# A change to a kernel

A Trainium2 kernel in raw Bass. Each change is traced through the code before it is run; then its result is given, and at the end why.

## The inputs

From the reference program:

~~~python
kernel_name = 'mk_flamingo_gated_d1_seqx_r8_7cd998'
~~~

The reference program's inputs, by name, type and shape:

~~~text
x: float32 [32, 56, 128]
ctx_1024: float32 [32, 1500, 128]
g_xattn: float32 [1]
g_ffn: float32 [1]
L0_xattn_qkv_w: float32 [384, 128]
L0_xattn_qkv_b: float32 [384]
L0_xattn_sa_out_w: float32 [128, 128]
L0_xattn_sa_out_b: float32 [128]
L0_xattn_in_proj_w: float32 [384, 128]
L0_xattn_in_proj_b: float32 [384]
L0_xattn_mha_out_w: float32 [128, 128]
L0_xattn_mha_out_b: float32 [128]
L0_xattn_lin1_w: float32 [512, 128]
L0_xattn_lin1_b: float32 [512]
L0_xattn_lin2_w: float32 [128, 512]
L0_xattn_lin2_b: float32 [128]
L0_xattn_ln1_g: float32 [128]
L0_xattn_ln1_b: float32 [128]
L0_xattn_ln2_g: float32 [128]
L0_xattn_ln2_b: float32 [128]
L0_xattn_ln3_g: float32 [128]
L0_xattn_ln3_b: float32 [128]
L0_ffn_router_w: float32 [4, 128, 4]
L0_ffn_router_b: float32 [4, 4]
L0_ffn_ln_g: float32 [4, 4, 128]
L0_ffn_ln_b: float32 [4, 4, 128]
L0_ffn_w1: float32 [4, 4, 128, 512]
L0_ffn_b1: float32 [4, 4, 512]
L0_ffn_w2: float32 [4, 4, 512, 128]
L0_ffn_b2: float32 [4, 4, 128]
~~~

## The kernel

This version passes the check below. Parts that the changes do not touch are left out, as marked.

~~~python
import concourse.bass as bass
from concourse import mybir
from contextlib import ExitStack
B, NQ, NKEY, C = 32, 56, 1500, 128
HEADS, HD = 8, 16
FF = 512
LAYERS, EXPERTS = 4, 4
TOK = B * NQ
P = 128
TP = PAIR = 2 * NQ
TILES = TOK // TP
KT, KP = 12, 125
QW = HEADS * NQ
STRIPS, SR = 4, 32
GROUPS, GT = 3, 4
KW = NKEY // GROUPS
CB = 8
CW = CB * NQ
CHUNKS = TOK // CW
CT = CW // TP
FT = FF // P
MS = 64.0
SQUARES = 9
COLUMNS = 10 + FT + LAYERS * EXPERTS
ROWS = 3 * P + LAYERS * EXPERTS + 2
EPS = 1e-5
WS = 64.0
def flamingo_block(nc, x, ctx_t, squares, columns, rows, dense, moe_columns, w1, w2, b2, out):
    f32, f16 = mybir.dt.float32, mybir.dt.float16
    ALU, ACT, AX = mybir.AluOpType, mybir.ActivationFunctionType, mybir.AxisListType
    add, sub, mul = ALU.add, ALU.subtract, ALU.mult
    es = ExitStack()
    with es:
        def sb(name, shape, dt=f32):
            return es.enter_context(nc.sbuf_tensor(name, shape, dt))
        def sem(name):
            return es.enter_context(nc.semaphore(name))
# ... lines 38 to 74 left out
        def early(words, dt=f32):
            v = q_region[:, at[0]:at[0] + words]
            at[0] += words
            return v if dt is f32 else v.bitcast(dt)
        k32 = [early(NKEY + 4) for i in range(2)]
        k16 = [early((NKEY + 4) // 2, f16) for i in range(2)]
        v_own = [early(KT * 2 * P).rearrange("p (t h w) -> p t h w", t=KT, h=HEADS) for i in range(2)]
        probs = [early(GT * QW).rearrange("p (s n) -> p s n", s=STRIPS) for i in range(2)]
        t32 = [sb(f"t32_{i}", [P, NKEY]) for i in range(2)]
        t_hi = [sb(f"t_hi{i}", [P, NKEY], f16) for i in range(2)]
        t_gate = sb("t_gate", [P, 1])
        t_lo = [sb(f"t_lo{i}", [P, NKEY], f16) for i in range(2)]
        qo = sb("qo", [P, B, PAIR])
        q16 = [sb(f"q16_{i}", [P, PAIR], f16) for i in range(2)]
        q32 = [sb(f"q32_{i}", [P, PAIR]) for i in range(2)]
        part_max = sb("part_max", [P, STRIPS, GROUPS])
        neg_max = sb("neg_max", [P, STRIPS])
        neg16 = sb("neg16", [P, STRIPS], f16)
        ident16 = sb("ident16", [P, P], f16)
        shift16 = [sb(f"shift16_{i}", [P, PAIR], f16) for i in range(2)]
        o_raw = sb("o_raw", [P, PAIR])
        sums = sb("sums", [P, PAIR])
        inverse = sb("inverse", [P, PAIR])
        w1_raw = sb("w1_raw", [P, EXPERTS, FF])
        w2_raw = sb("w2_raw", [P, EXPERTS * FT, P])
        def region(chunk, words, dt=f32, at=0):
            v = q_region[:, chunk * CB * QW + at:chunk * CB * QW + at + words]
            return v if dt is f32 else v.bitcast(dt)
        EW, HW = EXPERTS * FF // 2, FT * CW
# ... lines 104 to 128 left out
        psum = es.enter_context(nc.psum_tensor("psum", [P, 8, 512], f32))
        bank = [psum[:, i, :] for i in range(8)]
# ... lines 131 to 141 left out
        k_mm, k_done, k16_done, v_mm, v_done = (sem(n) for n in ("k_mm", "k_done", "k16_done", "v_mm", "v_done"))
        max_mm, max_read, neg_found, neg_ready, shift_mm, shift_ready = (
            sem(n) for n in ("max_mm", "max_read", "neg_found", "neg_ready", "shift_mm", "shift_ready"))
# ... lines 145 to 160 left out
        LN_IN, LN_ONE, LN_TWO, LN_THREE, LN_OUTER = range(5)
        LN_SLOT = (0, 1, 0, 1, 2)
        BR = 32
        def chunk(c):
            return slice(CT * c, CT * (c + 1)) if is_int(c) else bass.ds(c * CT, CT)
        def tiles_of(bank_i):
            return bank[bank_i][0:TP, :].rearrange("p (t c) -> p t c", t=CT)
        def units_before(l, g, e):
            return g * EXPERTS + (CHUNKS * EXPERTS * l + e)
# ... lines 170 to 177 left out
        def chained(engine, s, base):
            done = [0]
            def link(ins):
                done[0] += 1
                ins.then_inc(s, 1)
                engine.wait_ge(s, base + done[0])
            return link
        def router_terms(m):
            slot = m % 4
            return e_stds[0:TP, slot, :], lg_biases[0:TP, slot, :, :]
        def routed(m):
            return lg_two[:, m % 2], best_two[:, m % 2], second_two[:, m % 2]
        def follower(l, g):
            if is_int(g, 0):
                return CHUNKS * l + CHUNKS - 1, l, CHUNKS - 1
            if l == LAYERS - 1:
                return None
            return g + (CHUNKS * (l + 1) - 1), l + 1, g - 1
        def late(l, g):
            if l == 0 and g < 2:
                return None
            if is_int(g, 0):
                return follower(l - 1, CHUNKS - 1)
            return follower(l, g - 1)
        def settled(l, g):
            m = CHUNKS * l + g + 1
            return None if m == CHUNKS * LAYERS else (m, m % CHUNKS)
        block = es.enter_context(nc.Block())
        def seq_pairs(engine, step):
            step(0, 0)
            step(1, 1)
# ... lines 209 to 212 left out
            step(B - 1, 1)
        def asked(b):
            c, part = divmod(b - (CB + 1), CB)
            return (c, part) if 0 <= c < CHUNKS - 1 else (None, None)
        ASK_BANK, LAST_BANK = 4, 7
        def dense_bank(c, q):
            return q % 2 if c else (5, 6, 7, 0)[q]
        def dense_back(c):
            return 4 + c % 2
        def is_int(b, v=None):
            return type(b) is int and (v is None or b == v)
        def one(v, b):
            return v[:, b, :] if is_int(b) else v[:, bass.ds(b, 1), :].rearrange("p o w -> p (o w)")
        K_BANKS, V_BANKS, SHIFT_BANK = (7, 7, 6), (7, 7, 7), 5
        M_BANKS = (5, 6) * 6
        MAXES = STRIPS * GROUPS
        PAIRS = MAXES // 2
        @block.sync
        def _(sp):
            x_v = x.rearrange("(t p) c -> p t c", p=TP)
            for c in range(CHUNKS):
                sp.dma_start(x_tm[0:TP, chunk(c), :], x_v[:, chunk(c), :]).then_inc(x_loaded[c], 16)
            for b in range(2):
                sp.dma_start(t32[b][:], ctx_t[b]).then_inc(t_loaded[b], 16)
            sp.dma_start(dense_s[:], dense).then_inc(w_loaded, 16)
            sp.dma_start(moe_columns_s[:], moe_columns).then_inc(moe_loaded, 16)
            sp.dma_start(w1_raw[:], w1[0]).then_inc(w1_loaded, 16)
            sp.dma_start(w2_raw[:], w2[0]).then_inc(w2_loaded, 16)
            for l in range(LAYERS):
                sp.wait_ge(b2_cleared, l + 1)
                for row in (0, BR):
                    sp.dma_start(b2_raw[l][row:row + 1, :], b2[l:l + 1, :]).then_inc(b2_loaded, 16)
            def load_t(b, par):
                sp.wait_ge(t_split, b - 1)
                sp.dma_start(t32[par][:], ctx_t[b] if is_int(b) else ctx_t[bass.ds(b, 1), :, :].rearrange("o p n -> (o p) n")).then_inc(t_loaded[par], 16)
            with sp.Fori(1, B // 2) as i:
                for par in range(2):
                    load_t(i * 2 + par, par)
            for l in range(1, LAYERS):
                sp.wait_ge(w_split, 2 * EXPERTS * l - EXPERTS)
                sp.dma_start(w1_raw[:], w1[l]).then_inc(w1_loaded, 16)
                sp.wait_ge(w_split, 2 * EXPERTS * l)
                sp.dma_start(w2_raw[:], w2[l]).then_inc(w2_loaded, 16)
            out_v = out.rearrange("(t p) c -> p t c", p=TP)
            for g in range(CHUNKS):
                sp.wait_ge(out_ready, g + 1)
                sp.dma_start(out_v[:, chunk(g), :], x_tm[0:TP, chunk(g), :]).then_inc(out_stored, 16)
            sp.wait_ge(out_stored, 16 * CHUNKS)
        @block.gpsimd
        def _(pool):
            steps = [0]
            def step(ins):
                steps[0] += 1
                ins.then_inc(pool_step, 1)
                pool.wait_ge(pool_step, steps[0])
# ... lines 268 to 270 left out
            nc.gpsimd.memset(ones32[:], 1.0).then_inc(consts_made, 1)
            nc.gpsimd.memset(scale_h[:], MS / SR).then_inc(consts_made, 1)
            nc.gpsimd.memset(ones_w[:], 1.0).then_inc(consts_made, 1)
            nc.gpsimd.tensor_copy(ident16[:, :], ident[:, :]).then_inc(consts_made, 1)
            for i in range(2):
                nc.gpsimd.memset(v_own[i][0:KP, :, :, HD:SR], 1.0).then_inc(consts_made, 1)
            for l in range(LAYERS):
                nc.gpsimd.memset(b2_raw[l][:, :], 0.0).then_inc(b2_cleared, 1)
# ... lines 279 to 283 left out
            T = nc.gpsimd.tensor_tensor
            def scale(k, c):
                at = LN_SLOT[k], slice(CT * c, CT * (c + 1))
                pool.wait_ge(var_ready[k], c + 1)
                step(T(ln_scale[0:TP, *at], ln_var[0:TP, *at], neghalf[0:TP, :], ALU.pow))
                T(ln_shift[0:TP, *at], ln_neg[0:TP, *at], ln_scale[0:TP, *at], mul).then_inc(scale_ready[k], 1)
            def t_high(b, par):
                pool.wait_ge(t_loaded[par], 16 * (b // 2 + 1) if is_int(b) else (b - par) * 8 + 16)
                if not (is_int(b) and b < 2):
                    pool.wait_ge(v_mm, (b - 1) * GROUPS)
                T(t_gate[:, :], ones32[:, 0:1], ones32[:, 0:1], mul)
                nc.gpsimd.tensor_scalar(t_hi[par][:, :], t32[par][:, :], ones32[:, 0:1], 1.0, mul, mul).then_inc(t_cast, 1)
            def t_low(b, par):
                pool.wait_ge(t_cast, b + 1)
                T(t_lo[par][:, :], t32[par][:, :], t_hi[par][:, :], sub).then_inc(t_split, 1)
            def key_half(b, par, r):
                pool.wait_ge(k_done, b * GROUPS + (r + 1))
                keys = slice(r * KW, (r + 1) * KW)
                T(k16[par][:, keys], k32[par][:, keys], ones32[:, 0:1].to_broadcast([P, KW]), mul).then_inc(k16_done, 1)
            def query_half(b, par):
                pool.wait_ge(q_done, b // CB + 1 if is_int(b) else CHUNKS)
                nc.gpsimd.tensor_copy(q16[par][:, :], one(qo, b)[:, 0:PAIR]).then_inc(q16_done, 1)
            def query_copy(b, par):
                nc.gpsimd.tensor_copy(q32[par][:, :], one(qo, b)[:, 0:PAIR]).then_inc(q32_done, 1)
            scale(LN_IN, 0)
            scale(LN_IN, 1)
# ... lines 310 to 328 left out
            def residual_bias(c):
                if c == 0:
                    pool.wait_ge(rows_gated, 1)
                    pool.wait_ge(normed[LN_IN], CHUNKS)
                T(x_tm[0:TP, chunk(c), :], x_tm[0:TP, chunk(c), :], b3_row[0:TP, None, :].to_broadcast([TP, CT, P]), add).then_inc(x_biased, 1)
            def divide(b):
                pool.wait_ge(inv_ready, b + 1)
                T(qo[:, b, 0:PAIR], o_raw[:, 0:PAIR], inverse[:, :], mul).then_inc(ctx_done, 1)
            def split_piece(l, k):
                s, e = l % 2, k % EXPERTS
# ... lines 339 to 357 left out
            def sequence(b, par):
                if b < B - 2:
                    t_high(b + 2, par)
                    t_low(b + 2, par)
                    c, part = asked(b)
                    if part == 1:
                        scale(LN_TWO, c)
                    key_half(b + 2, par, 0)
                    query_half(b + 2, par)
                    key_half(b + 2, par, 1)
                    if b:
                        divide(b - 1)
                    key_half(b + 2, par, 2)
                    query_copy(b + 2, par)
                    if b < 2:
                        residual_bias(b)
                else:
                    if b == B - 2:
                        split_ready(0)
                    at = EXPERTS * (b - (B - 2))
                    for k in range(at, at + EXPERTS - 1):
                        split_piece(0, k)
                    divide(b - 1)
                    split_piece(0, at + EXPERTS - 1)
                    residual_bias(b - (B - 2) + 2)
# ... lines 383 to 385 left out
            TS = nc.gpsimd.tensor_scalar
            E_LINKS = 6
# ... lines 388 to 411 left out
            GATE_LINKS = 5
# ... lines 413 to 422 left out
            def weigh_experts(m, g):
# ... lines 424 to 428 left out
                link(T(best[a], best[a], picked[a], add))
                TS(comb_s[a, g, :, :], best[a], 0.5 / WS, None, mul).then_inc(comb_ready, 1)
            pool.wait_ge(w_loaded, 16)
            def first_routing(m):
                normalise_e(m, 0, lambda i: y_tm[0:TP, CT * m + i, :])
# ... lines 434 to 449 left out
            first_routing(3)
            def pieces(l, k0, k1):
                for k in range(k0, k1):
                    split_piece(l + 1, k)
# ... lines 454 to 478 left out
        def _(act):
            for dst, src in fold_loads:
                act.dma_start(dst, src).then_inc(fold_loaded, 16)
            def normalise(k, c, src, dst):
                act.wait_ge(scale_ready[k], c + 1)
                for i in range(CT):
                    t = CT * c + i
                    last = nc.scalar.activation(dst[0:TP, t, :], src(t, i), ACT.Identity, bias=ln_shift[0:TP, LN_SLOT[k], t:t + 1],
                                                scale=ln_scale[0:TP, LN_SLOT[k], t:t + 1])
                last.then_inc(normed[k], 1)
            def gained(c, bank_i, gain, s):
                a = {} if gain is None else {"scale": gain[:, 0:1], "bias": gain[:, 1:2]}
                nc.scalar.activation(f_t[:, c * CW:(c + 1) * CW], bank[bank_i][:, 0:CW], ACT.Identity, **a).then_inc(s, 1)
            def key_copy(b, par, r0=0, r1=GROUPS):
                for r in range(r0, r1):
                    act.wait_ge(k_mm, b * GROUPS + (r + 1))
                    nc.scalar.activation(k32[par][:, r * KW:(r + 1) * KW], bank[K_BANKS[r]][:, 0:KW], ACT.Copy, scale=1.0 / WS).then_inc(k_done, 1)
            def value_copy(b, par, g0=0, g1=GROUPS):
                for g in range(g0, g1):
                    act.wait_ge(v_mm, b * GROUPS + (g + 1))
                    nc.scalar.activation(v_own[par][0:KP, GT * g:GT * (g + 1), :, 0:HD],
                                         bank[V_BANKS[g]][0:KP, :].rearrange("p (t h w) -> p t h w", t=GT, h=HEADS), ACT.Copy, scale=1.0 / WS).then_inc(v_done, 1)
            def input_norm(c):
                normalise(LN_IN, c, lambda t, i: x_tm[0:TP, t, :], y_tm)
            def turned(c):
                act.wait_ge(y_tr, c + 1)
                gained(c, 0, None, y_tr_evac)
            def query_columns(c):
                act.wait_ge(q_mm, c + 1)
                for half in range(2):
                    last = nc.scalar.activation(qo[:, c * CB:(c + 1) * CB, half * NQ:(half + 1) * NQ],
                                                bank[3 + half][:, 0:CW].rearrange("p (b n) -> p b n", b=CB),
                                                ACT.Identity, bias=bq_s[half], scale=HD ** -0.5)
                last.then_inc(q_done, 1)
            def first_norm(c):
                normalise(LN_ONE, c, lambda t, i: z_tm[0:TP, t, :], z_tm)
# ... lines 515 to 517 left out
            turned(1)
            act.wait_ge(fold_loaded, 16 * len(fold_loads))
            nc.scalar.activation(gates, gates, ACT.Tanh).then_inc(gates_done, 1)
            key_copy(0, 0, 0, 1)
# ... lines 522 to 543 left out
            def probabilities(b, g, ring):
                act.wait_ge(score_mm, b * GROUPS + (g + 1))
                if not (is_int(b, 0) and g < 2):
                    act.wait_ge(pv_mm, b * GROUPS + (g - 1))
                nc.scalar.activation(probs[ring][0:KP, :, :], psum[0:KP, 0:STRIPS, 0:QW], ACT.Exp).then_inc(prob_done, 1)
            def copy_sums(b):
                act.wait_ge(pv_mm, b * GROUPS + GROUPS)
                if not is_int(b, 0):
                    act.wait_ge(ctx_done, b)
                nc.scalar.copy(o_raw[:, :], bank[4][:, 0:PAIR]).then_inc(o_copied, 1)
            def tokens_copy(c, bank_i):
                act.wait_ge(ca_back, c + 1)
                nc.scalar.copy(z_tm[0:TP, chunk(c), :], tiles_of(bank_i)).then_inc(ca_copied, 1)
            def second_norm(c):
                normalise(LN_TWO, c, lambda t, i: z_tm[0:TP, t, :], z_tm)
            def second_gained(c, bank_i):
                act.wait_ge(x2_tr, c + 1)
                gained(c, bank_i, ln2_s, x2_tr_evac)
            def dense_hidden(c, q):
                k = c * FT + q
                act.wait_ge(ff1_mm, k + 1)
                nc.scalar.activation(ffh[c][:, q, :], bank[dense_bank(c, q)][:, 0:CW], ACT.Relu, bias=l1b_s[:, q:q + 1]).then_inc(ff1_act, 1)
            def sequence(b, par):
                c, part = asked(b)
                probabilities(b, 0, par)
                if b:
                    copy_sums(b - 1)
                if part == 1:
                    tokens_copy(c, ASK_BANK)
                if part == 3:
                    second_gained(c, ASK_BANK)
                if b < B - 1:
                    value_copy(b + 1, 1 - par, 0, 1)
                probabilities(b, 1, 1 - par)
                if b == B - 1:
                    dense_hidden(0, 0)
                else:
                    value_copy(b + 1, 1 - par, 1, 2)
                    if part == 2:
                        second_norm(c)
                    value_copy(b + 1, 1 - par, 2, 3)
                if b < B - 2:
                    key_copy(b + 2, par, 0, 1)
                probabilities(b, 2, par)
                if b < B - 2:
                    key_copy(b + 2, par, 1, GROUPS)
            for b in range(B):
                sequence(b, b % 2)
            dense_hidden(0, 1)
            dense_hidden(0, 2)
            copy_sums(B - 1)
            nc.scalar.activation(gap[0:TP], gap[0:TP], ACT.Gelu)
            def split_xt(m, g):
                act.wait_ge(xt_mm, m + 1)
                nc.scalar.copy(xt_hi[:, bass.ds(g * CW, CW)], bank[6][:, 0:CW]).then_inc(xthi_done, 1)
            def gate(m):
                act.wait_ge(gap_ready, m + 1)
                nc.scalar.activation(gap[0:TP], gap[0:TP], ACT.Tanh, scale=0.5).then_inc(gate_tanh, 1)
            def bank_tiles(i_bank):
                return lambda t, i: bank[i_bank][0:TP, i * P:(i + 1) * P]
            def third_norm(c):
                normalise(LN_THREE, c, bank_tiles(dense_back(c)), z_tm)
            def outer_norm(c):
                normalise(LN_OUTER, c, lambda t, i: x_tm[0:TP, t, :], y_tm)
# ... lines 608 to 633 left out
                def half(q):
                    act.wait_ge(gelu_done, u * FT + (q + 1))
                    nc.scalar.copy(h_hi[par][:, q, :], h32[par][:, q, :]).then_inc(hhi_done, 1)
# ... lines 637 to 684 left out
        def _(dve):
            steps = [0]
            def step(ins):
                steps[0] += 1
                ins.then_inc(vec_step, 1)
                dve.wait_ge(vec_step, steps[0])
            V = nc.vector
            def variances(k, c, src):
                for i in range(CT):
                    last = V.bn_stats(stats[0:TP, i, :], src(CT * c + i, i))
                step(last)
                for i in range(CT):
                    last = V.bn_aggr(mv[0:TP, i, :], stats[0:TP, i, :])
                step(last)
                at = LN_SLOT[k], slice(CT * c, CT * (c + 1))
                V.tensor_scalar(ln_neg[0:TP, *at], mv[0:TP, :, 0], -1.0, None, mul)
                V.tensor_scalar(ln_var[0:TP, *at], mv[0:TP, :, 1], EPS, None, add).then_inc(var_ready[k], 1)
            def input_statistics(c):
                dve.wait_ge(x_loaded[c], 16)
                variances(LN_IN, c, lambda t, i: x_tm[0:TP, t, :])
            input_statistics(0)
            input_statistics(1)
            input_statistics(2)
            dve.wait_ge(fold_loaded, 16 * len(fold_loads))
            kv = squares_s[:, 5:7, :]
            step(V.tensor_scalar(kv, kv, WS, None, mul))
            step(V.tensor_copy(kv_hi[:], kv))
            V.tensor_tensor(kv_lo[:], kv, kv_hi[:], sub).then_inc(kv_split, 1)
            dve.wait_ge(folds_mm, 1)
# ... lines 714 to 717 left out
            V.tensor_copy(rw_sum[:].rearrange("p l e -> p (l e)"), bank[3][:, 260:276])
            step(V.tensor_scalar(rw_s, rw_s, WS, None, mul))
            step(V.tensor_copy(rw_hi[:], rw_s))
            V.tensor_tensor(rw_lo[:], rw_s, rw_hi[:], sub).then_inc(folds_done, 1)
            dve.wait_ge(folds_done, 2)
            input_statistics(3)
            def maximum(b, j):
                dve.wait_ge(max_mm, b * MAXES + (2 * j + 2))
                r, st = divmod(2 * j, STRIPS)
                V.tensor_reduce(out=part_max[0:PAIR, st:st + 2, r], in_=psum[0:PAIR, 5:7, 0:KW], axis=AX.X, op=ALU.max).then_inc(max_read, 1)
            def shift(b, par):
                dve.wait_ge(max_read, b * PAIRS + PAIRS)
                V.tensor_reduce(out=neg_max[0:PAIR, :], in_=part_max[0:PAIR, :, :], axis=AX.X, op=ALU.max, negate=True).then_inc(neg_found, 1)
                dve.wait_ge(neg_found, b + 1)
                V.tensor_scalar(neg16[0:PAIR, :], neg_max[0:PAIR, :], 1.0 / MS, None, mul).then_inc(neg_ready, 1)
                dve.wait_ge(shift_mm, b + 1)
                V.tensor_copy(shift16[par][:, :], bank[SHIFT_BANK][:, 0:PAIR]).then_inc(shift_ready, 1)
            def copy_b1(l, bank_i):
                dve.wait_ge(b1_mm, l + 1)
                V.tensor_copy(b1_rows[:, :], bank[bank_i][:, :]).then_inc(b1_copied, 1)
            def fold_b1(l, bank_i, at=256):
                dve.wait_ge(b1_turned, l + 1)
                turned = bank[bank_i][:, at:at + EXPERTS * FT].rearrange("p (q e) -> p e q", q=FT)
                V.tensor_tensor(b1_fold[l % 2][:].rearrange("p (e q) -> p e q", e=EXPERTS), turned,
                                b1_s[:, l, :].rearrange("p (e q) -> p e q", e=EXPERTS), add).then_inc(b1_done, 1)
            def attended(c):
                z = z_tm[0:TP, chunk(c), :]
                dve.wait_ge(normed[LN_IN], c + 1)
                if c < 2:
                    step(V.tensor_tensor(z, y_tm[0:TP, chunk(c), :], sa_bias[0:TP, None, :].to_broadcast([TP, CT, P]), add))
                dve.wait_ge(sa_mm, c + 1)
                V.tensor_tensor(z, tiles_of(1), z if c < 2 else y_tm[0:TP, chunk(c), :], add).then_inc(sa_added, 1)
            def first_statistics(c):
                dve.wait_ge(sa_added, c + 1)
                variances(LN_ONE, c, lambda t, i: z_tm[0:TP, t, :])
            def first_gained(c):
                dve.wait_ge(z_tr, c + 1)
                V.tensor_scalar(f_t[:, c * CW:(c + 1) * CW], bank[2][:, 0:CW], ln1_s[:, 0:1], ln1_s[:, 1:2], mul, add).then_inc(z_tr_evac, 1)
# ... lines 756 to 781 left out
            own_sums = [HD + i % HD for i in range(SR)]
            def gather_sums(b):
                dve.wait_ge(o_copied, b + 1)
                V.stream_shuffle(sums[:, :], o_raw[:, :], own_sums).then_inc(sums_ready, 1)
            def invert_sums(b):
                dve.wait_ge(sums_ready, b + 1)
                if b:
                    dve.wait_ge(ctx_done, b)
                V.reciprocal(inverse[:, :], sums[:, :]).then_inc(inv_ready, 1)
            def to_residual(c, bank_i, bias, s):
                V.scalar_tensor_tensor(out=f_t[:, c * CW:(c + 1) * CW], in0=bank[bank_i][:, 0:CW], scalar=bias[:, 0:1],
                                       in1=f_t[:, c * CW:(c + 1) * CW], op0=add, op1=add).then_inc(s, 1)
            def asked_residual(c, bank_i):
                dve.wait_ge(ca_mm, c + 1)
                to_residual(c, bank_i, ca_bias, ca_added)
            def tile_statistics(c):
                dve.wait_ge(ca_copied, c + 1)
                for i in range(CT):
                    last = V.bn_stats(stats[0:TP, i, :], z_tm[0:TP, CT * c + i, :])
                step(last)
            def token_variances(k, c):
                for i in range(CT):
                    last = V.bn_aggr(mv[0:TP, i, :], stats[0:TP, i, :])
                step(last)
                at = LN_SLOT[k], slice(CT * c, CT * (c + 1))
                V.tensor_scalar(ln_neg[0:TP, *at], mv[0:TP, :, 0], -1.0, None, mul)
                V.tensor_scalar(ln_var[0:TP, *at], mv[0:TP, :, 1], EPS, None, add).then_inc(var_ready[k], 1)
            def sequence(b, par):
                more = b < B - 1
                c, part = asked(b)
                for j in range(PAIRS):
                    if more:
                        maximum(b + 1, j)
                    if j == 1:
                        if part == 0:
                            asked_residual(c, ASK_BANK)
                        if part == 1:
                            tile_statistics(c)
                    if b and j == 2:
                        gather_sums(b - 1)
                    if part == 1 and j == 3:
                        token_variances(LN_TWO, c)
                    if b and j == 4:
                        invert_sums(b - 1)
                if more:
                    shift(b + 1, 1 - par)
            def output_bias(l):
                if l == 0:
                    dve.wait_ge(b2_loaded, 16 * 2 * LAYERS)
                rows = slice(0, P)
                step(V.tensor_scalar(b2_raw[l][rows, :], b2_raw[l][rows, :], WS, None, mul))
                step(V.tensor_copy(b2_parts[l][rows, :], b2_raw[l][rows, :]))
                V.tensor_tensor(b2_parts[l][BR:BR + 1, :], b2_raw[l][BR:BR + 1, :], b2_parts[l][BR:BR + 1, :], sub).then_inc(b2_ready, 1)
# ... lines 835 to 840 left out
            def bank_tiles(i_bank):
                return lambda t, i: bank[i_bank][0:TP, i * P:(i + 1) * P]
            def outer_residual(c):
                dve.wait_ge(normed[LN_THREE], c + 1)
                z, xc = z_tm[0:TP, chunk(c), :], x_tm[0:TP, chunk(c), :]
                step(V.tensor_tensor(z, z, g3_row[0:TP, None, :].to_broadcast([TP, CT, P]), mul))
                dve.wait_ge(x_biased, c + 1)
                step(V.tensor_tensor(xc, xc, z, add))
                variances(LN_OUTER, c, lambda t, i: x_tm[0:TP, t, :])
            def e_statistics(m, src):
                if not is_int(m, 0):
                    dve.wait_ge(e_normed, m)
                for i in range(CT):
                    last = V.bn_stats(e_stats_s[0:TP, i, :], src(i))
                last.then_inc(e_stats, 1)
            def split_xt(m, g):
                dve.wait_ge(xthi_done, m + 1)
                V.tensor_tensor(xt_lo[:, bass.ds(g * CW, CW)], bank[6][:, 0:CW], xt_hi[:, bass.ds(g * CW, CW)], sub).then_inc(xtlo_done, 1)
            RANK_LINKS = 5
# ... lines 860 to 883 left out
            def dense_residual(c):
                dve.wait_ge(ff2_mm, c + 1)
                to_residual(c, 2 + c % 2, l2b_s, ff2_added)
            def third_variances(c):
                dve.wait_ge(ff_back, c + 1)
                variances(LN_THREE, c, bank_tiles(dense_back(c)))
            def routing_statistics(c):
                dve.wait_ge(normed[LN_OUTER], c + 1)
                e_statistics(c, lambda i: y_tm[0:TP, CT * c + i, :])
# ... lines 893 to 909 left out
            def low_parts(l, g, e):
                u, par = units_before(l, g, e), e % 2
                for q in range(FT):
                    dve.wait_ge(hhi_done, u * FT + (q + 1))
                    V.tensor_tensor(h_lo[par][:, q, :], h32[par][:, q, :], h_hi[par][:, q, :], sub).then_inc(hlo_done, 1)
# ... lines 915 to 933 left out
            def finish(g):
                V.scalar_tensor_tensor(out=x_tm[0:TP, chunk(g), :], in0=y_grp[0:TP],
                                       scalar=gates[0:TP, 1:2], in1=x_tm[0:TP, chunk(g), :], op0=mul, op1=add).then_inc(out_ready, 1)
# ... lines 937 to 1002 left out
        def _(pe):
            def mm(dst, lhs, rhs, start=True, stop=True):
                return nc.tensor.matmul(dst, lhs, rhs, start=start, stop=stop)
            pe.wait_ge(fold_loaded, 16 * len(fold_loads))
            pe.wait_ge(consts_made, 6)
            mm(bank[3][:, 0:128], sa_wv_s, sa_wot_s)
# ... lines 1009 to 1012 left out
            def to_features(c, src, bank_i, s):
                for i in range(CT):
                    last = nc.tensor.transpose(bank[bank_i][:, i * TP:(i + 1) * TP], src[0:TP, CT * c + i, :], ident[0:TP, 0:TP])
                last.then_inc(s, 1)
            def to_tokens(c, bank_i, s):
                for i in range(CT):
                    t = CT * c + i
                    last = nc.tensor.transpose(bank[bank_i][0:TP, i * P:(i + 1) * P], f_t[:, t * TP:(t + 1) * TP], ident[:])
                last.then_inc(s, 1)
            def queries(c):
                if c == 0:
                    pe.wait_ge(folds_done, 2)
                else:
                    pe.wait_ge(q_done, c)
                for half in range(2):
                    last = mm(bank[3 + half][:, 0:CW], wq_s[half], f_t[:, c * CW:(c + 1) * CW])
                last.then_inc(q_mm, 1)
            def key_rows(b, par, r):
                if r == 0:
                    pe.wait_ge(t_split, b + 1)
                dst, keys = bank[K_BANKS[r]][:, 0:KW], slice(r * KW, (r + 1) * KW)
                mm(dst, kv_hi[:, 0, :], t_hi[par][:, keys], True, False)
                mm(dst, kv_hi[:, 0, :], t_lo[par][:, keys], False, False)
                mm(dst, kv_lo[:, 0, :], t_hi[par][:, keys], False, True).then_inc(k_mm, 1)
            def value_tiles(b, par, g, i0=0, i1=GT):
                for i in range(i0, i1):
                    t = GT * g + i
                    dst, keys = bank[V_BANKS[g]][0:KP, i * P:(i + 1) * P], slice(t * KP, (t + 1) * KP)
                    mm(dst, t_hi[par][:, keys], kv_hi[:, 1, :], True, False)
                    mm(dst, t_hi[par][:, keys], kv_lo[:, 1, :], False, False)
                    last = mm(dst, t_lo[par][:, keys], kv_hi[:, 1, :], False, True)
                if i1 == GT:
                    last.then_inc(v_mm, 1)
            def maximum(b, par, k):
                r, st = divmod(k, STRIPS)
                rows = slice(st * SR, (st + 1) * SR)
                if k == 0:
                    pe.wait_ge(q16_done, b + 1)
                if st == 0:
                    pe.wait_ge(k16_done, b * GROUPS + (r + 1))
                mm(bank[M_BANKS[k]][0:PAIR, 0:KW], q16[par][rows, :], k16[par][rows, r * KW:(r + 1) * KW]).then_inc(max_mm, 1)
            def spread_shift(b):
                pe.wait_ge(neg_ready, b + 1)
                for st in range(STRIPS):
                    last = mm(bank[SHIFT_BANK][st * SR:(st + 1) * SR, 0:PAIR], neg16[0:PAIR, st:st + 1].to_broadcast([PAIR, SR]),
                              ident16[0:PAIR, 0:PAIR])
                last.then_inc(shift_mm, 1)
            def scores(b, par, g):
                if g == 0:
                    pe.wait_ge(q32_done, b + 1)
                    pe.wait_ge(shift_ready, b + 1)
                if not (is_int(b, 0) and g == 0):
                    pe.wait_ge(prob_done, b * GROUPS + g)
                for st in range(STRIPS):
                    rows = slice(st * SR, (st + 1) * SR)
                    nc.tensor.matmul(bank[st][0:KP, 0:QW].rearrange("p (t n) -> p t n", t=GT), scale_h[rows, 0:KP],
                                     shift16[par][rows, None, :].to_broadcast([SR, GT, PAIR]), start=True, stop=False)
                for i in range(GT):
                    t = GT * g + i
                    for st in range(STRIPS):
                        rows = slice(st * SR, (st + 1) * SR)
                        last = mm(bank[st][0:KP, i * PAIR:(i + 1) * PAIR], k32[par][rows, t * KP:(t + 1) * KP],
                                  q32[par][rows, :], False, i == GT - 1)
                last.then_inc(score_mm, 1)
            def weighted(b, par, g, ring, i0=0, i1=GT):
                if i0 == 0:
                    pe.wait_ge(prob_done, b * GROUPS + (g + 1))
                    if g == 0:
                        pe.wait_ge(v_done, b * GROUPS + GROUPS)
                        if not is_int(b, 0):
                            pe.wait_ge(o_copied, b)
                for i in range(i0, i1):
                    t = GT * g + i
                    for half in range(2):
                        for st in range(STRIPS):
                            last = nc.tensor.matmul(bank[4][st * SR:(st + 1) * SR, half * NQ:(half + 1) * NQ], v_own[par][0:KP, t, 2 * st + half, :],
                                                    probs[ring][0:KP, st, i * PAIR + half * NQ:i * PAIR + (half + 1) * NQ],
                                                    start=t == 0 and half == 0, stop=t == KT - 1, skip_group_check=True)
                if i1 == GT:
                    last.then_inc(pv_mm, 1)
# ... lines 1093 to 1100 left out
            def fold_b1_columns(l, bank_i, at=256):
                pe.wait_ge(b1_copied, l + 1)
                for q in range(FT):
                    dst = bank[bank_i][:, at + q * EXPERTS:at + (q + 1) * EXPERTS]
                    last = mm(dst, b1_rows[:, q * P:(q + 1) * P], ident[:, :].rearrange("p (e r) -> p e r", e=EXPERTS)[:, :, 0:1])
                last.then_inc(b1_turned, 1)
            def turn_input(c):
                pe.wait_ge(normed[LN_IN], c + 1)
                if c:
                    pe.wait_ge(y_tr_evac, c)
                to_features(c, y_tm, 0, y_tr)
# ... lines 1112 to 1124 left out
            def turn_first(c):
                pe.wait_ge(normed[LN_ONE], c + 1)
                if c:
                    pe.wait_ge(z_tr_evac, c)
                to_features(c, z_tm, 2, z_tr)
            def ask(c):
                pe.wait_ge(z_tr_evac, c + 1)
                queries(c)
            def first_maxima(k):
                if k:
                    pe.wait_ge(max_read, k // 2)
                else:
                    pe.wait_ge(k_done, GROUPS)
                maximum(0, 0, k)
                maximum(0, 0, k + 1)
            def first_values(g):
                pe.wait_ge(k_done, 2) if g == 0 else pe.wait_ge(v_done, g)
                value_tiles(0, 0, g)
            turn_input(0)
            turn_input(1)
            attend_self(0)
            pe.wait_ge(kv_split, 1)
            key_rows(0, 0, 0)
            attend_self(1)
            pe.wait_ge(k_done, 1)
            key_rows(0, 0, 1)
            key_rows(0, 0, 2)
# ... lines 1152 to 1167 left out
            turn_first(2)
            pe.wait_ge(v_done, GROUPS)
            key_rows(1, 1, 0)
            first_maxima(6)
            ask(2)
            first_maxima(8)
            turn_first(3)
            pe.wait_ge(k_done, GROUPS + 1)
            key_rows(1, 1, 1)
            fold_b1_columns(0, 0)
# ... lines 1178 to 1183 left out
            def project(c, bank_i):
                pe.wait_ge(ctx_done, (c + 1) * CB)
                for k in range(2):
                    last = mm(bank[bank_i][:, 0:CW], wo_s[k], qo[:, c * CB:(c + 1) * CB, k * NQ:(k + 1) * NQ], k == 0, k == 1)
                last.then_inc(ca_mm, 1)
            def asked_tokens(c, bank_i):
                pe.wait_ge(ca_added, c + 1)
                to_tokens(c, bank_i, ca_back)
            def asked_features(c, bank_i):
                pe.wait_ge(normed[LN_TWO], c + 1)
                to_features(c, z_tm, bank_i, x2_tr)
            def dense_rows(c, q):
                k = c * FT + q
                if q == 0:
                    if c == 0:
                        pe.wait_ge(w_loaded, 16)
                    pe.wait_ge(x2_tr_evac, c + 1)
                if k == 4:
                    pe.wait_ge(ff1_act, 4)
                if k >= 6:
                    pe.wait_ge(ff1_act, k - 1)
                mm(bank[dense_bank(c, q)][:, 0:CW], l1_s[:, q * P:(q + 1) * P], f_t[:, c * CW:(c + 1) * CW]).then_inc(ff1_mm, 1)
# ... lines 1206 to 1212 left out
            def dense_tokens(c):
                pe.wait_ge(ff2_added, c + 1)
                if c == 0:
                    pe.wait_ge(o_copied, B)
                if c >= 2:
                    pe.wait_ge(normed[LN_THREE], c - 1)
                to_tokens(c, dense_back(c), ff_back)
            def sequence(b, par):
                more, keys = not is_int(b, B - 1), not (is_int(b) and b >= B - 2)
                def maxima(k):
                    if k == 0:
                        pe.wait_ge(k_done, b * GROUPS + 2 * GROUPS)
                    else:
                        pe.wait_ge(max_read, (b + 1) * PAIRS + k // 2)
                    maximum(b + 1, 1 - par, k)
                    maximum(b + 1, 1 - par, k + 1)
                scores(b, par, 0)
                if more:
                    maxima(0)
                if not is_int(b, 0):
                    weighted(b - 1, 1 - par, 2, 1 - par)
                if more:
                    value_tiles(b + 1, 1 - par, 0, 0, 2)
                    maxima(2)
                    c, part = asked(b)
                    if part == 0:
                        pe.wait_ge(o_copied, b)
                        project(c, ASK_BANK)
                    if part == 1:
                        pe.wait_ge(o_copied, b)
                        asked_tokens(c, ASK_BANK)
                    if part == 3:
                        pe.wait_ge(o_copied, b)
                        asked_features(c, ASK_BANK)
                    value_tiles(b + 1, 1 - par, 0, 2, 4)
                else:
                    dense_rows(0, 0)
                scores(b, par, 1)
                if more:
                    maxima(4)
                    pe.wait_ge(v_done, b * GROUPS + (GROUPS + 1))
                    value_tiles(b + 1, 1 - par, 1)
                    c, part = asked(b)
                    if part == 0:
                        pe.wait_ge(ca_added, c + 1)
                    if part == 1:
                        pe.wait_ge(ca_copied, c + 1)
                    if part == 3:
                        pe.wait_ge(x2_tr_evac, c + 1)
                weighted(b, par, 0, par, 0, 2)
                if more:
                    maxima(6)
                weighted(b, par, 0, par, 2, 4)
                if not more:
                    dense_rows(0, 1)
                if more:
                    pe.wait_ge(v_done, b * GROUPS + (GROUPS + 2))
                    value_tiles(b + 1, 1 - par, 2)
                    maxima(8)
                scores(b, par, 2)
                if keys:
                    pe.wait_ge(v_done, b * GROUPS + 2 * GROUPS)
                    key_rows(b + 2, par, 0)
                if more:
                    maxima(10)
                weighted(b, par, 1, 1 - par)
                if not more:
                    dense_rows(0, 2)
                if keys:
                    pe.wait_ge(k_done, b * GROUPS + (2 * GROUPS + 1))
                    key_rows(b + 2, par, 1)
                if more:
                    spread_shift(b + 1)
                if keys:
                    key_rows(b + 2, par, 2)
            for b in range(B):
                sequence(b, b % 2)
            weighted(B - 1, 1, 2, 1)
            def transposes_e(m, g):
                pe.wait_ge(e_normed, m + 1)
                if not is_int(m, 0):
# ... lines 1294 to 1335 left out
            def hidden(l, g, e):
# ... lines 1337 to 1340 left out
                for q in range(FT):
# ... lines 1342 to 1345 left out
                    mm(dst, w1_hi[s][:, w], xt_lo[:, toks], False, False)
                    mm(dst, w1_lo[s][:, w], xt_hi[:, toks], False, True).then_inc(hid_mm, 1)
            def output(l, g, e):
                u, s, par = units_before(l, g, e), l % 2, e % 2
# ... lines 1350 to 1414 left out
_OUT = (B, NQ, C)
def kernel(**inputs):
# ... lines 1417 to 1424 left out
    def own_heads(w, half):
        keep = _np.arange(C) // HD % 2 == half
        return _np.where(keep, w, _np.zeros_like(w))
    def own_rows(half):
        w, at = _np.zeros((P, C), out_w.dtype), out_w.T.reshape(4, 2, HD, C)
        for st in range(4):
            w[32 * st:32 * st + HD] = at[st, half]
        return w
# ... lines 1433 to 1456 left out
    for name, v in layout.items():
        v = _np.ascontiguousarray(v)
        arrays[f"in_{name}"] = v
        args.append(nc.dram_tensor(f"in_{name}", v.shape, _mybir.dt.from_np(v.dtype), kind="ExternalInput").ap())
    args.append(nc.dram_tensor("out", (TOK, C), _mybir.dt.float32, kind="ExternalOutput").ap())
# ... lines 1462 to 1465 left out
~~~

## The check

Each version is built for the chip and then run in the instruction-level simulator with its race detector on. The run must end, and the outputs must be finite and agree with the reference within bounds. A version can fail by a data race, a semaphore race, a deadlock, NaN or inf, wrong values, a read of memory that it has not written, or a refusal by the build. The simulator fills memory that was never written with NaN and refuses most reads of bytes that still belong to an earlier tile.

## Change 1, to the kernel above

~~~diff
--- before.py
+++ after.py
@@ -87,7 +87,7 @@
         qo = sb("qo", [P, B, PAIR])
         q16 = [sb(f"q16_{i}", [P, PAIR], f16) for i in range(2)]
         q32 = [sb(f"q32_{i}", [P, PAIR]) for i in range(2)]
-        part_max = sb("part_max", [P, STRIPS, GROUPS])
+        part_max = sb("part_max", [P, STRIPS, GROUPS + 1])
         neg_max = sb("neg_max", [P, STRIPS])
         neg16 = sb("neg16", [P, STRIPS], f16)
         ident16 = sb("ident16", [P, P], f16)
@@ -223,10 +223,16 @@
             return type(b) is int and (v is None or b == v)
         def one(v, b):
             return v[:, b, :] if is_int(b) else v[:, bass.ds(b, 1), :].rearrange("p o w -> p (o w)")
-        K_BANKS, V_BANKS, SHIFT_BANK = (7, 7, 6), (7, 7, 7), 5
-        M_BANKS = (5, 6) * 6
-        MAXES = STRIPS * GROUPS
-        PAIRS = MAXES // 2
+        V_BANKS, SHIFT_BANK, MAX_BANK = (7, 7, 7), 5, 5
+        def key_banks(b):
+            return (7, 7, 6) if b < 2 else (7, 6, 7)
+        def max_pieces(b):
+            if b == 0:
+                return [(st, r, r * KW, (r + 1) * KW) for r in range(GROUPS) for st in (0, 2)]
+            return [(0, 0, 0, 330), (2, 0, 0, 500), (0, 1, 330, 660), (2, 1, 500, 1000),
+                    (0, 3, 990, 1500), (0, 2, 660, 990), (2, 2, 1000, 1500)]
+        def pieces_until(b):
+            return 0 if b == 0 else len(max_pieces(0)) + (b - 1) * len(max_pieces(1))
         @block.sync
         def _(sp):
             x_v = x.rearrange("(t p) c -> p t c", p=TP)
@@ -492,7 +498,7 @@
             def key_copy(b, par, r0=0, r1=GROUPS):
                 for r in range(r0, r1):
                     act.wait_ge(k_mm, b * GROUPS + (r + 1))
-                    nc.scalar.activation(k32[par][:, r * KW:(r + 1) * KW], bank[K_BANKS[r]][:, 0:KW], ACT.Copy, scale=1.0 / WS).then_inc(k_done, 1)
+                    nc.scalar.activation(k32[par][:, r * KW:(r + 1) * KW], bank[key_banks(b)[r]][:, 0:KW], ACT.Copy, scale=1.0 / WS).then_inc(k_done, 1)
             def value_copy(b, par, g0=0, g1=GROUPS):
                 for g in range(g0, g1):
                     act.wait_ge(v_mm, b * GROUPS + (g + 1))
@@ -568,12 +574,12 @@
                 probabilities(b, 0, par)
                 if b:
                     copy_sums(b - 1)
+                if b < B - 1:
+                    value_copy(b + 1, 1 - par, 0, 1)
                 if part == 1:
                     tokens_copy(c, ASK_BANK)
                 if part == 3:
                     second_gained(c, ASK_BANK)
-                if b < B - 1:
-                    value_copy(b + 1, 1 - par, 0, 1)
                 probabilities(b, 1, 1 - par)
                 if b == B - 1:
                     dense_hidden(0, 0)
@@ -582,11 +588,9 @@
                     if part == 2:
                         second_norm(c)
                     value_copy(b + 1, 1 - par, 2, 3)
-                if b < B - 2:
-                    key_copy(b + 2, par, 0, 1)
                 probabilities(b, 2, par)
                 if b < B - 2:
-                    key_copy(b + 2, par, 1, GROUPS)
+                    key_copy(b + 2, par)
             for b in range(B):
                 sequence(b, b % 2)
             dense_hidden(0, 1)
@@ -702,6 +706,7 @@
             def input_statistics(c):
                 dve.wait_ge(x_loaded[c], 16)
                 variances(LN_IN, c, lambda t, i: x_tm[0:TP, t, :])
+            step(V.memset(part_max[:], -3.0e38))
             input_statistics(0)
             input_statistics(1)
             input_statistics(2)
@@ -722,11 +727,12 @@
             dve.wait_ge(folds_done, 2)
             input_statistics(3)
             def maximum(b, j):
-                dve.wait_ge(max_mm, b * MAXES + (2 * j + 2))
-                r, st = divmod(2 * j, STRIPS)
-                V.tensor_reduce(out=part_max[0:PAIR, st:st + 2, r], in_=psum[0:PAIR, 5:7, 0:KW], axis=AX.X, op=ALU.max).then_inc(max_read, 1)
+                st, slot, k0, k1 = max_pieces(b)[j]
+                dve.wait_ge(max_mm, 2 * (pieces_until(b) + j + 1))
+                V.tensor_reduce(out=part_max[0:PAIR, st:st + 2, slot], in_=psum[0:PAIR, MAX_BANK:MAX_BANK + 2, 0:k1 - k0],
+                                axis=AX.X, op=ALU.max).then_inc(max_read, 1)
             def shift(b, par):
-                dve.wait_ge(max_read, b * PAIRS + PAIRS)
+                dve.wait_ge(max_read, pieces_until(b + 1))
                 V.tensor_reduce(out=neg_max[0:PAIR, :], in_=part_max[0:PAIR, :, :], axis=AX.X, op=ALU.max, negate=True).then_inc(neg_found, 1)
                 dve.wait_ge(neg_found, b + 1)
                 V.tensor_scalar(neg16[0:PAIR, :], neg_max[0:PAIR, :], 1.0 / MS, None, mul).then_inc(neg_ready, 1)
@@ -809,20 +815,20 @@
             def sequence(b, par):
                 more = b < B - 1
                 c, part = asked(b)
-                for j in range(PAIRS):
+                for j in range(len(max_pieces(1))):
                     if more:
                         maximum(b + 1, j)
-                    if j == 1:
+                    if b and j == 1:
+                        gather_sums(b - 1)
+                    if j == 2:
                         if part == 0:
                             asked_residual(c, ASK_BANK)
                         if part == 1:
                             tile_statistics(c)
-                    if b and j == 2:
-                        gather_sums(b - 1)
-                    if part == 1 and j == 3:
+                    if b and j == 3:
+                        invert_sums(b - 1)
+                    if part == 1 and j == 4:
                         token_variances(LN_TWO, c)
-                    if b and j == 4:
-                        invert_sums(b - 1)
                 if more:
                     shift(b + 1, 1 - par)
             def output_bias(l):
@@ -1030,7 +1036,7 @@
             def key_rows(b, par, r):
                 if r == 0:
                     pe.wait_ge(t_split, b + 1)
-                dst, keys = bank[K_BANKS[r]][:, 0:KW], slice(r * KW, (r + 1) * KW)
+                dst, keys = bank[key_banks(b)[r]][:, 0:KW], slice(r * KW, (r + 1) * KW)
                 mm(dst, kv_hi[:, 0, :], t_hi[par][:, keys], True, False)
                 mm(dst, kv_hi[:, 0, :], t_lo[par][:, keys], False, False)
                 mm(dst, kv_lo[:, 0, :], t_hi[par][:, keys], False, True).then_inc(k_mm, 1)
@@ -1043,14 +1049,16 @@
                     last = mm(dst, t_lo[par][:, keys], kv_hi[:, 1, :], False, True)
                 if i1 == GT:
                     last.then_inc(v_mm, 1)
-            def maximum(b, par, k):
-                r, st = divmod(k, STRIPS)
-                rows = slice(st * SR, (st + 1) * SR)
-                if k == 0:
+            def maxima(b, par, j):
+                st, slot, k0, k1 = max_pieces(b)[j]
+                if j:
+                    pe.wait_ge(max_read, pieces_until(b) + j)
+                else:
                     pe.wait_ge(q16_done, b + 1)
-                if st == 0:
-                    pe.wait_ge(k16_done, b * GROUPS + (r + 1))
-                mm(bank[M_BANKS[k]][0:PAIR, 0:KW], q16[par][rows, :], k16[par][rows, r * KW:(r + 1) * KW]).then_inc(max_mm, 1)
+                pe.wait_ge(k16_done, b * GROUPS + (k1 + KW - 1) // KW)
+                for i in range(2):
+                    rows = slice((st + i) * SR, (st + i + 1) * SR)
+                    mm(bank[MAX_BANK + i][0:PAIR, 0:k1 - k0], q16[par][rows, :], k16[par][rows, k0:k1]).then_inc(max_mm, 1)
             def spread_shift(b):
                 pe.wait_ge(neg_ready, b + 1)
                 for st in range(STRIPS):
@@ -1131,12 +1139,9 @@
                 pe.wait_ge(z_tr_evac, c + 1)
                 queries(c)
             def first_maxima(k):
-                if k:
-                    pe.wait_ge(max_read, k // 2)
-                else:
+                if k == 0:
                     pe.wait_ge(k_done, GROUPS)
-                maximum(0, 0, k)
-                maximum(0, 0, k + 1)
+                maxima(0, 0, k // 2)
             def first_values(g):
                 pe.wait_ge(k_done, 2) if g == 0 else pe.wait_ge(v_done, g)
                 value_tiles(0, 0, g)
@@ -1219,22 +1224,25 @@
                 to_tokens(c, dense_back(c), ff_back)
             def sequence(b, par):
                 more, keys = not is_int(b, B - 1), not (is_int(b) and b >= B - 2)
-                def maxima(k):
-                    if k == 0:
-                        pe.wait_ge(k_done, b * GROUPS + 2 * GROUPS)
-                    else:
-                        pe.wait_ge(max_read, (b + 1) * PAIRS + k // 2)
-                    maximum(b + 1, 1 - par, k)
-                    maximum(b + 1, 1 - par, k + 1)
+                def next_maxima(j):
+                    if j == 0:
+                        pe.wait_ge(k_done, (b + 1) * GROUPS + (2 if b else GROUPS))
+                    maxima(b + 1, 1 - par, j)
+                c, part = asked(b)
+                if more and b:
+                    pe.wait_ge(shift_ready, b + 1)
+                    next_maxima(0)
                 scores(b, par, 0)
                 if more:
-                    maxima(0)
-                if not is_int(b, 0):
+                    next_maxima(1 if b else 0)
+                if b:
                     weighted(b - 1, 1 - par, 2, 1 - par)
                 if more:
+                    pe.wait_ge(k_done, (b + 2) * GROUPS)
                     value_tiles(b + 1, 1 - par, 0, 0, 2)
-                    maxima(2)
-                    c, part = asked(b)
+                    if not b:
+                        next_maxima(1)
+                    value_tiles(b + 1, 1 - par, 0, 2, 4)
                     if part == 0:
                         pe.wait_ge(o_copied, b)
                         project(c, ASK_BANK)
@@ -1244,46 +1252,44 @@
                     if part == 3:
                         pe.wait_ge(o_copied, b)
                         asked_features(c, ASK_BANK)
-                    value_tiles(b + 1, 1 - par, 0, 2, 4)
+                    next_maxima(2)
                 else:
                     dense_rows(0, 0)
                 scores(b, par, 1)
                 if more:
-                    maxima(4)
+                    next_maxima(3)
                     pe.wait_ge(v_done, b * GROUPS + (GROUPS + 1))
                     value_tiles(b + 1, 1 - par, 1)
-                    c, part = asked(b)
                     if part == 0:
                         pe.wait_ge(ca_added, c + 1)
                     if part == 1:
                         pe.wait_ge(ca_copied, c + 1)
                     if part == 3:
                         pe.wait_ge(x2_tr_evac, c + 1)
-                weighted(b, par, 0, par, 0, 2)
-                if more:
-                    maxima(6)
-                weighted(b, par, 0, par, 2, 4)
+                weighted(b, par, 0, par)
                 if not more:
                     dense_rows(0, 1)
                 if more:
+                    next_maxima(4)
                     pe.wait_ge(v_done, b * GROUPS + (GROUPS + 2))
                     value_tiles(b + 1, 1 - par, 2)
-                    maxima(8)
+                    next_maxima(5)
                 scores(b, par, 2)
+                if more:
+                    next_maxima(6)
                 if keys:
                     pe.wait_ge(v_done, b * GROUPS + 2 * GROUPS)
                     key_rows(b + 2, par, 0)
-                if more:
-                    maxima(10)
                 weighted(b, par, 1, 1 - par)
                 if not more:
                     dense_rows(0, 2)
                 if keys:
-                    pe.wait_ge(k_done, b * GROUPS + (2 * GROUPS + 1))
+                    pe.wait_ge(max_read, pieces_until(b + 2))
                     key_rows(b + 2, par, 1)
                 if more:
                     spread_shift(b + 1)
                 if keys:
+                    pe.wait_ge(k_done, b * GROUPS + (2 * GROUPS + 1))
                     key_rows(b + 2, par, 2)
             for b in range(B):
                 sequence(b, b % 2)
~~~

### Trace

1. The diff, in order.
 - `part_max` grows from 3 to 4 slots per strip (48 to 64 bytes per partition).
 - `K_BANKS`, `M_BANKS`, `MAXES` and `PAIRS` go. `key_banks`, `max_pieces`, `pieces_until` and `MAX_BANK = 5` come.
 - ACT: `key_copy` takes `key_banks(b)`; `value_copy(b+1, ., 0, 1)` precedes the asked copies; all of `key_copy(b+2)` follows `probabilities(b, 2)`.
 - DVE: a memset of `part_max`; `maximum` and `shift` count pieces; the sequence loop makes 7 trips, with the side work moved.
 - PE: `key_rows` uses `key_banks`; `maxima` replaces `maximum`; `first_maxima` is shortened; `sequence` is reordered with new waits on `shift_ready`, `k_done` and `max_read`.

2. Piece coverage. For b=0, j runs r = 0,0,1,1,2,2 with st = 0,2: six pieces of 500 keys. For b>=1, strips 0-1 cover 0-330, 330-660, 660-990 and 990-1500 in slots 0,1,2,3; strips 2-3 cover 0-500, 500-1000 and 1000-1500 in slots 0,1,2. No key is missed. The widest piece is 510 fp32 = 2040 bytes, inside a 2 KiB bank.

3. Is slot 3 read unwritten? `shift` reduces `part_max[0:PAIR, :, :]`, all four slots. At b=0 no piece writes slot 3, and strips 2-3 never do. `step(V.memset(part_max[:], -3.0e38))` is DVE's first printed instruction and waits on `vec_step`; the value is finite in fp32 and loses every maximum. The real slots are rewritten for every b, so no stale maximum survives.

4. Semaphore counts. `pieces_until` is 0, 6, 13, ..., with 7 per batch. PE increments `max_mm` twice per piece; DVE waits `2 * (pieces_until(b) + j + 1)`: b=0 j=0 gives 2, b=1 j=0 gives 14, b=31 j=6 gives 2*(216+1... ) to be redone in the next step. `max_read` rises once per piece, by DVE alone.

5. Correction of that last number: `pieces_until(31)` = 6+30*7 = 216, so j=6 waits 2*223 = 446, and PE has incremented 2*(6+31*7) = 446. `shift(31)` waits `pieces_until(32)` = 223, also exact. Sequence b=0 issues pieces 0,1,2,3,4,5,6 (the `1 if b else 0` and `if not b` branches); b>=1 issues 0 before `scores`, 1 after, then 2 to 6. Seven each.

6. `k16` waits: `(k1 + KW - 1) // KW` gives 1,1,2,2,3,3,3 for the seven pieces. Piece 3 ends at 1000, needing two groups; piece 2 ends at 660, also two. Each covers its reads.

7. Bank 5 at the early `next_maxima(0)`: does it overwrite the shift before DVE copies it? `pe.wait_ge(shift_ready, b + 1)` stands in front, and `shift_ready` is incremented by that copy. For b=0, `scores(0, 0, 0)` waits `shift_ready` 1 first. `spread_shift(b+1)` needs `neg_ready`, after all seven reads. Bank 5 closes.

8. Bank 6 now holds key row 1 for b>=2. `key_rows(b+2, par, 1)` follows `pe.wait_ge(max_read, pieces_until(b + 2))`: at b=0, 13, all of batch 1's pieces. ACT's copy must end before the next maxima: at b=1, `k_done` is awaited at 2*3+2 = 8, which covers rows 0 and 1. For batch 1 row 2 is in bank 6, and the b=0 branch waits 3+3 = 6. At b=30 the value is 95, reachable out of 96.

9. Bank 7 carries key rows 0 and 2 and all values. Row 2 of b+1 may still be unread when `next_maxima(0)` passes, but only banks 5, 6, 0-3 and 4 are touched until `pe.wait_ge(k_done, (b + 2) * GROUPS)` precedes `value_tiles`. Value groups 1 and 2 wait `v_done` 3b+4 and 3b+5; key row 0 waits 3b+6; row 2 waits `k_done` 3b+7, row 0's copy. The Trainium skill's PSUM page makes cross-engine overlap on one bank and quadrant an error; none is left here.

10. Operand reuse. `k32[par]` is overwritten by `key_copy(b+2)` after `k_mm`, whose matmuls stand after `scores(b, par, 2)`; the skill's TensorE page has matmuls start and complete in program order. `k16[par]` and `q16[par]` are refilled by Pool behind `k_done` of b+2, long after batch b's maxima in sequence b-1. `v_own[1-par]` is rewritten behind `v_mm` of value tiles that PE issues after `weighted(b-1, ., 2)`. `shift16` is likewise behind `shift_mm`.

11. Deadlock, ACT against PE, sequence b. ACT: prob 0, copy_sums, value 0, asked copy, prob 1, value 1, norm, value 2, prob 2, keys. PE: scores 0, weighted(b-1, 2), value 0 in full, asked work, scores 1, value 1, weighted 0, value 2, scores 2, key row 0, weighted 1. Could ACT sit on `value_copy` 0 while PE needs a token copy? Value 0 is complete before `asked_tokens`, so no. Prob 2 needs `pv_mm` 3b+1 and score 2, both before PE's wait for key row 0's copy.

12. DVE against PE at b=9 (c=0, part 0). `gather_sums(8)` after piece 1 needs `copy_sums(8)`, hence `weighted(8, ., 2)`, which PE issues after piece 1 without waiting on a later read. `project` precedes piece 2; `asked_residual` follows `maximum` 2; PE's piece 3 needs only read 2. The `ca_added` wait before `weighted` is then met. At b=10, `tile_statistics` needs `ca_copied`, whose producers precede piece 2. At `j == 4`, variances use the completed stats.

13. Pool against PE. Batch b+1's key halves are in Pool's sequence b-1; its `divide(b-2)` needs DVE's `j == 3` of sequence b-1, whose pieces use k16 of batch b from Pool's sequence b-2. `scale(LN_TWO, c)` stands after `t_low` and needs only that same DVE sequence. No cycle forms.

14. Last trip b=31: `more` is false, DVE still runs `gather_sums(30)` and `invert_sums(30)`. `dense_rows` 0 and 1 use banks 5 and 6, free through `shift_ready` 32; row 2 uses bank 7, after `weighted` waited `v_done` 96.

15. The DVE calls for batch 0's maxima, and PE's and ACT's preambles, are partly left out; the printed `first_maxima(k)` maps k to j = k//2 with matching counts. Legality: fp16 slices start at even bytes, the memset targets SBUF, N is at most 510.

16. Weighing: no fault was met. The riskiest access is key row 1 in bank 6, shared with the maxima; it is closed by `pe.wait_ge(max_read, pieces_until(b + 2))` on entry and the `k_done` wait in `next_maxima(0)` on exit. The forecast is a pass, with the unseen preamble as the remaining doubt.

Verdict before the run: it passes the check (chance of passing: 88 in 100).

### Result

The version passed the check. It also gave the right result on a Trainium2 chip.

## Why change 1 passed

A near version failed with a data race:

~~~text
PsumBankConflict: PSUM bank conflict (core 0): PE WRITE(psum) and the earlier DVE READ(psum) both use PSUM bank 5, partitions 0-31, and nothing orders them: the earlier instruction is DVE instruction #125 and engine PE is only synchronized with DVE instructions through #124.
Prior Instruction I-3942 : DVE TensorCopy wait:S[shift_mm]>=2 out=[dt.float16@shift16_1_set:[[112, 128], [1, 112]]] in=[dt.float32@psum_set+2560:[[4096, 128], [1, 112]]]  update:S[shift_ready]++1
[cut]
~~~

From that version to this one:

~~~diff
--- before.py
+++ after.py
@@ -1231,4 +1231,5 @@
                 c, part = asked(b)
                 if more and b:
+                    pe.wait_ge(shift_ready, b + 1)
                     next_maxima(0)
                 scores(b, par, 0)
~~~

The easiest place to break was the hoisted `next_maxima(0)`. It writes bank 5 through `bank[MAX_BANK + i]`, while `spread_shift(b)` has left batch b's shift in that bank for DVE to copy into `shift16`. In the kernel before this change, `maxima(0)` came after `scores(b, par, 0)`, whose `pe.wait_ge(shift_ready, b + 1)` ordered the copy first. The hoist loses that cover, and the added `pe.wait_ge(shift_ready, b + 1)` in front of `next_maxima(0)` restores it, because the copy itself increments `shift_ready`.

The near version differs by that line alone. Its message names DVE instruction #125: a TensorCopy that waits `S[shift_mm]>=2`, reads psum offset 2560 (5 * 512, bank 5), writes `shift16_1` and updates `shift_ready`. That is batch 1's copy. The PE write carries no source line; it is likely the first matmul of `maxima(2, 0, 0)` in sequence b = 1. The waits of that path are `k_done`, `q16_done` and `k16_done`, none of them raised by DVE. PE knew DVE only through #124, likely the `neg_ready` writer that `spread_shift` waits on.

The rule comes from the message and from the Trainium skill's PSUM page: two engines on one bank and quadrant need an order.

The trace in hindsight. The deciding step is 7: it asks about exactly this overwrite and closes it with the line whose absence failed.

Step 6 is false: it gives the `k16_done` groups as "1,1,2,2,3,3,3". The sixth piece ends at 990, and (990 + 499) // 500 is 2, so the list is 1,1,2,2,3,2,3. Two groups hold 1000 keys, so the read is still covered.

Step 4's unfinished b=31 figure is put right in step 5 (446).

Step 15 rested on left-out preambles; the pass settles that doubt for the simulator, and the chip gave the right result.

To carry over. When a PE write to a reused PSUM bank is moved ahead of a block, list the waits inside that block that ordered the bank's last reader, and check that one that covers that reader (here the one on its own semaphore, `shift_ready`) now stands before the write.
